# A change to a kernel

A Trainium2 kernel in raw Bass. Each change is traced through the code before it is run; then its result is given, and at the end why.

## The inputs

The reference program's inputs, by name, type and shape:

~~~text
L0_attn_hidden: float32 [16, 256, 128]
L0_attn_W_ctrl: float32 [128, 864]
L0_attn_b_ctrl: float32 [864]
L0_attn_W_block: float32 [64, 2, 2]
L0_attn_qconv_w: float32 [128, 4]
L0_attn_kconv_w: float32 [128, 4]
L0_attn_vconv_w: float32 [128, 4]
L0_attn_rms_m_w: float32 [8]
L0_attn_rms_v_w: float32 [128]
L0_attn_W_out: float32 [256, 128]
L0_attn_b_out: float32 [128]
L0_ffn_w_gate: float32 [352, 128]
L0_ffn_w_up: float32 [352, 128]
L0_ffn_w_down: float32 [128, 352]
~~~

## The kernel

This version passes the check below. Parts that the changes do not touch are left out, as marked.

~~~python
import concourse.bass as bass
from concourse import mybir
from contextlib import ExitStack
NB, NT, D = 16, 256, 128
NH, HD = 16, 8
F = 352
TAPS = 4
CT = 32
EARLY = 10
NC = NT // CT
NM = CT // 2
NTOK = NB * CT
NG = NTOK // 128
# ... lines 14 to 20 left out
def build(nc, hidden, wcols, bcols, conv_rows, conv_cols, wblk, wffn_gate, wffn_up, wffn_down,
          wout, rmsm_col, rmsv_col, b_og, b_out, out, zscr, abscr, rscr):
    fp32, i32 = mybir.dt.float32, mybir.dt.int32
    ALU, ACT, AX = mybir.AluOpType, mybir.ActivationFunctionType, mybir.AxisListType
    MUL, ADD, SUB = ALU.mult, ALU.add, ALU.subtract
    with ExitStack() as ctx:
        def sb(name, shape):
            return ctx.enter_context(nc.sbuf_tensor(name, shape, fp32))
# ... lines 29 to 34 left out
        ident = sb("ident", [128, 128])
        ones_row = sb("ones_row", [1, 128])
        ones_col = sb("ones_col", [128, 1])
        eps = sb("eps", [128, 4])
        w_all = sb("w_all", [128, 928])
        W_UG, W_ANG, W_CAND, W_Q, W_AB, W_OG = 0, 128, 256, 384, 768, 800
# ... lines 41 to 55 left out
        NWQ = 6 * 128 + F
        HID = [sb(f"HID{p}", [128, NG * F]) for p in range(2)]
        HM = sb("HM", [128, NG * F])
        wq_src = HID[1][:, 0:NWQ]
        PQ = sb("PQ", [128, 2, NM, 128])
# ... lines 61 to 65 left out
        w_gu = sb("w_gu", [128, 2, F])
        w_dn = sb("w_dn", [128, 3, 128])
        X = sb("X", [128, NG, 128])
        XR = sb("XR", [128, NG, 128])
        XN = [sb(f"XN{p}", [128, NG, 128]) for p in range(2)]
# ... lines 71 to 76 left out
        SG = [sb(f"SG{i}", [128, F]) for i in range(2)]
        h_s = sb("h_s", [128, 4, NG * F // QB])
        HQT = [sb(f"HQT{i}", [128, 3, 128]) for i in range(2)]
        GT = [sb(f"GT{p}", [128, 512]) for p in range(2)]
        GL = sb("GL", [128, 512])
        GG = sb("GG", [128, 512])
        V2, SM = sb("V2", [128, 512]), sb("SM", [128, 512])
        v_s = sb("v_s", [128, 2, NG])
        XNT = [sb(f"XNT{p}", [128, NB, CT]) for p in range(2)]
        Z = sb("Z", [128, NZ, NTOK])
        AB = sb("AB", [32, NTOK])
        CAND, UPD, RET = sb("CAND", [128, 512]), sb("UPD", [128, 512]), sb("RET", [128, 512])
        YA, YN = sb("YA", [128, 512]), sb("YN", [128, 512])
        OC = sb("OC", [128, 2, NTOK])
        VSQ = V2
# ... lines 92 to 98 stand in the diff
        BC = [sb(f"BC{p}", [128, 2, 2, NM]) for p in range(2)]
        GA = [sb(f"GA{p}", [128, 2, NM]) for p in range(2)]
        A1B0 = sb("A1B0", [128, 2, NM])
        T1, T2 = sb("T1", [128, LO, NM]), sb("T2", [128, LO, NM])
        KH = [sb(f"KH{p}", [128, NM, 2, LO]) for p in range(2)]
        S = sb("S", [128, 2 * NM + 1, 2, HD, HD])
        MP = sb("MP", [128, 2, LO, HD])
        PD = sb("PD", [128, 2, 2, HD])
        DT = [sb(f"DT{p}", [128, NM, 2, LO]) for p in range(2)]
        OP = sb("OP", [128, 2, 128])
        OS = sb("OS", [128, 128])
        VP = sb("VP", [128, LO, 3])
# ... lines 111 to 117 stand in the diff
        XT_B, GATE_B, UP_B, HT_B, M_B, V_B = (bank(n) for n in ("XT_B", "GATE_B", "UP_B", "HT_B", "M_B", "V_B"))
# ... lines 119 to 124 stand in the diff
        x_in, xr_in, z_st, ro_st, oc_in, out_st = (sem(n) for n in (
            "x_loaded", "residual_loaded", "z_stored", "reads_stored", "outs_loaded", "out_stored"))
        lb_qkv, lb_in = two("relaid_qkv_loaded"), two("relaid_rest_loaded")
        ab_in, ab_st = two("alpha_beta_loaded"), sem("alpha_beta_stored")
        zq_st, vo_st, ov_in = sem("z_qkv_stored"), sem("vec_stored"), sem("vec_outs_loaded")
        names = ("ln_stats ln_aggr ln_std ln_rstd xn_ready pj_done pj_evac f_evac n_ready f_ready sc_ready "
                 "rc_done sq_ready ss_ready st_ready ri_ready prepb cq_ready reads_early prod pred delta outer osum state gs "
                 "vprod vec reads rd_red r_odd rsq rms_sum rms_sd rms_inv vsq fin_m fin_v vsd vinv v2 sm outsum out_ready "
                 "qxd qxp xq_tr xqt gu sg hmul qhd qhp ht_tr ht dn gl gg og gt").split()
        s = {n: sem(n) for n in names}
        block = ctx.enter_context(nc.Block())
        def num(ch):
            return 2 * ch[0] + ch[1]
        def move(ch, d):
            return ch[0] + (ch[1] + d) // 2, (ch[1] + d) % 2
        def past(value):
            return not isinstance(value, int) or value > 0
        def counts(eng, *values):
            return [x if isinstance(x, int) else eng.snap(eng.to_reg(x)) for x in values]
        def steps_of(eng, ch):
            start = num(ch) * CT if isinstance(ch[0], int) else (num(ch) * CT) % NT
            return bass.ds(start if isinstance(start, int) else eng.snap(eng.to_reg(start), min_val=0, max_val=NT - CT), CT)
        def run_chunks(eng, before, body, after):
# ... lines 148 to 150 left out
            with eng.Fori(1, NC // 2 - 1) as i:
                body((i, 0), None)
                body((i, 1), None)
            for c in (NC - 2, NC - 1):
                body((c // 2, c % 2), c)
            after()
        def has(c, d):
            return c is None or 0 <= c + d < NC
# ... lines 159 to 175 left out
        def heads(ap):
            return ap.rearrange("q (h i) m -> q h i m", i=HD)
        def coef(ap):
            return bcast(ap, 2, HD)
        def prepb_norm(eng, tt, ch):
# ... lines 181 to 185 left out
            if past(NM * (c - 1)):
                eng.wait_ge(s["state"], NM * (c - 1))
            if past(6 * (c - 2) + 4):
                eng.wait_ge(s["reads"], 6 * (c - 2) + 4)
            lb = LB[p][:, :, 0:2, :].rearrange("q (h i) n t -> q h i (n t)", i=HD)
            tt(QK[p][:, :, :, :].rearrange("q (h i) n t -> q h i (n t)", i=HD), lb,
                            bcast(sr[:, :, :], 2, HD), MUL).then_inc(s["prepb"], 1)
# ... lines 193 to 198 left out
        def prepb_pair(eng, tt, ch):
# ... lines 200 to 213 left out
            kh = KH[p][:, :, :, :].rearrange("q m x (h i) -> q x h i m", i=HD)
# ... lines 215 to 227 left out
        def _(sp):
# ... lines 229 to 256 left out
            def load_qkv(ch):
                (k, p), c = ch, num(ch)
                n_zq_st, n_state, n_vec, n_prepb = counts(sp, 16 * c + 16, NM * (c - 1), CT * (c - 1), 14 * (c - 1))
# ... lines 260 to 300 left out
            def before():
# ... lines 302 to 311 left out
                for n, w in enumerate((wffn_gate, wffn_up)):
                    for t in range(3):
                        r = min(128, F - 128 * t)
# ... lines 315 to 321 left out
            def body(ch, c):
                nxt, nxt2, prv, prv2 = move(ch, 1), move(ch, 2), move(ch, -1), move(ch, -2)
                if c == 0:
                    store_qkv(nxt)
                if has(c, 1):
                    load_qkv(nxt)
                if c == 0:
                    store_rest(nxt)
                if has(c, 1):
                    load_rest(nxt)
                if has(c, -2):
                    load_residual(prv2)
                if has(c, -1):
                    relay_vec(prv)
                if has(c, 2):
                    store_qkv(nxt2)
                if has(c, -1):
                    relay_reads(prv)
                if has(c, 2):
                    store_rest(nxt2)
            def after():
                last = (NC // 2 - 1, 1)
                load_residual((NC // 2 - 1, 0))
                relay_vec(last)
                relay_reads(last)
                store_out(sp, (NC // 2 - 1, 0), range(4))
                load_residual(last)
                store_out(sp, last, range(2, 4))
            run_chunks(sp, before, body, after)
        @block.gpsimd
        def _(pool):
# ... lines 353 to 356 left out
            def quant_round(xh, xm, sc, dsem, dval, psem, base, n):
                pool.wait_ge(dsem, dval)
                g.tensor_tensor(xh, xh, xm, ADD).then_inc(psem, 1)
# ... lines 360 to 377 left out
            def h_round(ch):
                c = num(ch)
                quant_round(HID[ch[1]][:, :], HM[:, :], None, s["qhd"], 6 * c + 6, s["qhp"], 4 * c, NG * F)
                g.tensor_tensor(HID[ch[1]][:, :].rearrange("q (n b) -> q n b", b=QB), HID[ch[1]][:, :].rearrange("q (n b) -> q n b", b=QB),
                                bcast(h_s[:, 1, :], 2, QB), MUL).then_inc(s["qhp"], 1)
            def state_slot(p, m):
                return 2 * NM if (p == 0 and m == 0) else NM * p + m
            def reads_times(ch, x, m0, m1, slot, done=s["reads"]):
                p, n = ch[1], m1 - m0
                q = (even if x == 0 else odd)(QK[p], 0)
                g.tensor_tensor(PQ[:, x, m0:m1, :].rearrange("q m (l j) -> q m l j", j=HD),
                                S[:, slot:slot + n].rearrange("q m h i j -> q m (h i) j"),
                                bcast(q[:, :, m0:m1].rearrange("q l m -> q m l"), 3, HD), MUL).then_inc(done, 1)
            def own_delta(ch, m0, m1, done, n):
                p = ch[1]
                g.tensor_tensor(TD[:, m0:m1, :].rearrange("q m (h j) -> q m h j", j=HD),
                                DT[p][:, m0:m1, 0, :].rearrange("q m (h j) -> q m h j", j=HD),
                                bcast(BC[p][:, 1, :, m0:m1].rearrange("q h m -> q m h"), 3, HD), MUL).then_inc(done, n)
            def reads_odd(ch):
                c, p = num(ch), ch[1]
                pool.wait_ge(s["state"], NM * c + NM)
                if past(2 * c):
                    pool.wait_ge(s["rd_red"], 2 * c)
                reads_times(ch, 1, 0, NM, NM * p + 1)
            def reads_even(ch):
                c, p = num(ch), ch[1]
                reads_times(ch, 0, 0, 1, state_slot(p, 0))
                reads_times(ch, 0, 1, NM, NM * p + 1)
                own_delta(ch, 0, NM, s["reads"], 1)
            def early_odd(ch):
                c, p = num(ch), ch[1]
                pool.wait_ge(s["state"], NM * c + EARLY)
                pool.wait_ge(s["rd_red"], 2 * c - 1)
                reads_times(ch, 1, 0, EARLY, NM * p + 1, s["reads_early"])
            def early_even(ch):
                c, p = num(ch), ch[1]
                pool.wait_ge(s["rd_red"], 2 * c)
                reads_times(ch, 0, 0, EARLY, NM * p, s["reads_early"])
                own_delta(ch, 0, EARLY, s["reads_early"], 1)
            def late_reads(ch):
                c, p = num(ch), ch[1]
                pool.wait_ge(s["state"], NM * c + NM)
                reads_times(ch, 1, EARLY, NM, NM * p + 1 + EARLY)
                reads_times(ch, 0, EARLY, NM, NM * p + EARLY)
                own_delta(ch, EARLY, NM, s["reads"], 2)
            def reads_norm(ch):
# ... lines 424 to 427 left out
                for x in range(2):
                    g.tensor_tensor(RO[p][:, :, x:CT:2].rearrange("q (h j) m -> q m h j", j=HD),
                                    R[:, x].rearrange("q m (h j) -> q m h j", j=HD),
                                    bcast(rq[:, x * 32:x * 32 + 32].rearrange("q (m h) -> q m h", h=2), 3, HD),
# ... lines 432 to 451 left out
            def finish(ch):
# ... lines 453 to 458 left out
                g.tensor_tensor(SM[:, :], SM[:, :], XR[:, :, :].rearrange("q g d -> q (g d)"), ADD)\
                    .then_inc(s["out_ready"], 1)
            def before():
                g.memset(wq_src[:, 0:768], 0.0).then_inc(cst, 1)
                g.memset(ident[:, :], 0.0).then_inc(cst, 1)
                g.memset(ones_row[:, :], 1.0).then_inc(cst, 1)
                g.memset(ones_col[:, :], 1.0).then_inc(cst, 1)
                g.memset(eps[:, 0:1], 1e-5).then_inc(cst, 1)
                g.memset(eps[:, 1:2], 1e-12).then_inc(cst, 1)
                g.memset(eps[:, 2:3], 1e-6).then_inc(cst, 1)
                g.memset(S[:, 2 * NM:2 * NM + 1], 0.0).then_inc(cst, 1)
# ... lines 470 to 475 left out
                g.affine_select(out=ident[:, :], in_=ident[:, :], compare_op=ALU.not_equal, fill=1.0, base=0,
# ... lines 477 to 482 left out
                g.tensor_tensor(wq_h[:, :], wq_h[:, :], wq_m[:, :], ADD).then_inc(cact, 1)
# ... lines 484 to 489 left out
            def body(ch, c):
                nxt, nxt2, prv, prv2 = move(ch, 1), move(ch, 2), move(ch, -1), move(ch, -2)
                if c == 0:
                    angle_rest(nxt)
                if has(c, -1):
                    reads_odd(prv)
                x_scaled(ch)
                x_round(ch)
                if c == 0:
                    ret_cand(nxt)
                if has(c, -1):
                    h_round(prv)
                if has(c, -1):
                    reads_even(prv)
                if has(c, 2):
                    angle_rest(nxt2)
                if has(c, 1):
                    prepb_norm(pool, g.tensor_tensor, nxt)
                if has(c, -2):
                    finish(prv2)
                if has(c, 1):
                    prepb_pair(pool, g.tensor_tensor, nxt)
                if c == NC - 1:
# ... lines 513 to 515 left out
                if has(c, -1):
                    reads_norm(prv)
                if has(c, 2):
                    ret_cand(nxt2)
                if c != NC - 1:
                    h_scaled(ch)
                if has(c, -1):
                    gates(prv)
            def after():
                last = (NC // 2 - 1, 1)
                late_reads(last)
                reads_norm(last)
                finish((NC // 2 - 1, 0))
                gates(last)
            run_chunks(pool, before, body, after)
        @block.scalar
        def _(act):
            a = nc.scalar
            def load_x(ch):
# ... lines 535 to 538 left out
                for l in range(4):
                    act.dma_start(X[l * CT:(l + 1) * CT, :, :], hid_g[l, steps, :, :]).then_inc(x_in, 16)
            def ln_sqrt(ch):
                c, p = num(ch), ch[1]
                act.wait_ge(s["ln_aggr"], NG * c + NG)
                a.activation(ln_sd[p][:, :, 0], ln_mv[p][:, :, 1], ACT.Sqrt, bias=eps[:, 0:1]).then_inc(s["ln_std"], 1)
            def ln_normal(ch):
# ... lines 546 to 551 left out
                for t in range(NG):
                    a.activation(XN[p][:, t, :], X[:, t, :], ACT.Identity, bias=ln_sd[p][:, t, 2:3],
# ... lines 554 to 561 left out
            def evac_qkv(ch, n, first=False):
# ... lines 563 to 569 left out
                if first:
                    t0 = TAPS - 1
                    for t in range(t0):
                        a.activation(dst[:, :, t], src[:, :, t], ACT.Silu, bias=conv_bias[:, n, TAPS - 1 - t:TAPS - t])
                a.activation(dst[:, :, t0:], src[:, :, t0:], ACT.Silu, bias=conv_bias[:, n, 0:1]).then_inc(s["pj_evac"], 1)
            def evac_cand(ch):
# ... lines 576 to 579 left out
                a.activation(CAND[:, :], PJ[0][:, :], ACT.Silu, bias=b_all[:, 2:3]).then_inc(s["pj_evac"], 1)
            def evac_ang(ch):
# ... lines 582 to 585 left out
                a.activation(YA[:, :], PJ[1][:, :], ACT.Identity, bias=ang_bias[:, :], scale=1.0 / TWO_PI)\
# ... lines 587 to 593 left out
            def evac_gates(ch):
# ... lines 595 to 600 left out
                a.activation(UPD[:, :], PJ[0][:, :], ACT.Sigmoid, bias=b_all[:, 0:1])
                a.activation(RET[:, :], PJ[0][:, :], ACT.Sigmoid, bias=neg_bug[:, :], scale=-1.0).then_inc(s["pj_evac"], 1)
# ... lines 603 to 605 left out
                a.activation(AB[:, :], PJ[1][0:32, :], ACT.Sigmoid, bias=b_all[0:32, 6:7]).then_inc(s["pj_evac"], 1)
# ... lines 607 to 611 left out
                a.activation(GT[p][:, :], M_B[:, :], ACT.Sigmoid).then_inc(s["gt"], 1)
            def squares(ch):
                (k, p), c = ch, num(ch)
                act.wait_ge(lb_qkv[p], 16 * k + 16)
                if past(c):
                    act.wait_ge(s["ss_ready"], c)
                if past(c - 2):
                    act.wait_ge(s["rms_sum"], c - 2)
                a.activation(SQ[:, :, :], LB[p][:, :, 0:2, :].rearrange("q l n t -> q l (n t)"), ACT.Square)\
                    .then_inc(s["sq_ready"], 1)
            def norms_sqrt(ch):
                c = num(ch)
# ... lines 624 to 630 stand in the diff
                if past(NG * c):
                    act.wait_ge(s["gu"], NG * c)
                a.activation(XQT[:, :], XT_B[:, :], ACT.Copy).then_inc(s["xqt"], 1)
            def silu_gate(ch, t):
                c = num(ch)
                act.wait_ge(s["gu"], NG * c + t + 1)
                if past(NG * c + t - 1):
                    act.wait_ge(s["hmul"], NG * c + t - 1)
                a.activation(SG[t % 2][:, :], GATE_B[:, 0:F], ACT.Silu).then_inc(s["sg"], 1)
            def copy_ht(ch, t):
                c = num(ch)
                act.wait_ge(s["ht_tr"], NG * c + t + 1)
# ... lines 643 to 645 left out
                a.activation(HQT[t % 2][0:F - 256, 2, :], HT_B[0:F - 256, 256:384], ACT.Copy).then_inc(s["ht"], 1)
# ... lines 647 to 658 left out
            def reads_square(ch, banks=R_B):
                c = num(ch)
                act.wait_ge(s["rd_red"], 2 * c + 2)
                if past(c):
                    act.wait_ge(s["rms_sum"], c)
                act.wait_ge(s["ss_ready"], min(c + 3, NC) if isinstance(c, int) else c + 3)
                a.activation(R[:, 0].rearrange("q m l -> q (m l)"), banks[0], ACT.Copy)
                a.activation(RS[:, 0:256], banks[0], ACT.Square, scale=HD ** -0.5)
                act.wait_ge(s["r_odd"], c + 1)
                a.activation(RS[:, 256:512], R[:, 1].rearrange("q m l -> q (m l)"), ACT.Square, scale=HD ** -0.5)\
                    .then_inc(s["rsq"], 1)
            def reads_sqrt(ch):
                c = num(ch)
# ... lines 672 to 678 stand in the diff
                act.wait_ge(s["sm"], c + 1)
                a.activation(VSQ[:, :], OC[:, 1, :], ACT.Square, scale=D ** -0.5).then_inc(s["vsq"], 1)
            def vec_sqrt(ch):
                c = num(ch)
                act.wait_ge(s["fin_v"], c + 1)
                a.activation(v_s[:, 0, :], VV, ACT.Sqrt, bias=eps[:, 2:3]).then_inc(s["vsd"], 1)
            def vec_scale(ch):
                c = num(ch)
                act.wait_ge(s["vinv"], c + 1)
                act.wait_ge(s["sm"], c + 1)
                for t in range(NG):
                    ins = a.activation(V2[:, t * 128:(t + 1) * 128], V_B[:, t * 128:(t + 1) * 128], ACT.Copy,
                                       scale=v_s[:, 1, t:t + 1])
                ins.then_inc(s["v2"], 1)
            def before():
# ... lines 694 to 720 left out
                for n in range(2):
                    act.wait_ge(wt_tr, n + 1)
                    a.activation(w_gu[:, n, :], (GATE_B, UP_B)[n][:, 0:F], ACT.Copy).then_inc(wt_ev, 1)
                act.wait_ge(wt_tr, 3)
                a.activation(w_dn[:, 0:2, :], XT_B[:, 0:256].rearrange("q (n d) -> q n d", d=128), ACT.Copy)
                a.activation(w_dn[0:F - 256, 2, :], XT_B[0:F - 256, 256:384], ACT.Copy).then_inc(wt_ev, 1)
            def body(ch, c):
                nxt, nxt2, prv, prv2 = move(ch, 1), move(ch, 2), move(ch, -1), move(ch, -2)
                if c == 0:
                    sine(nxt)
                    evac_gates(nxt)
                if has(c, 2):
                    ln_sqrt(nxt2)
                    ln_normal(nxt2)
                if has(c, 1):
                    squares(nxt)
                if has(c, -1):
# ... lines 738 to 746 stand in the diff
                if has(c, 3):
                    load_x(move(ch, 3))
                silu_gate(ch, 0)
                if has(c, -2):
                    vec_square(prv2)
                    vec_sqrt(prv2)
                    vec_scale(prv2)
                if has(c, 2):
                    evac_qkv(nxt2, 0)
                silu_gate(ch, 1)
                if has(c, 2):
# ... lines 758 to 761 left out
                if has(c, -1):
                    reads_square(prv)
# ... lines 764 to 766 left out
                if has(c, -1):
                    reads_sqrt(prv)
                if has(c, 2):
                    evac_gates(nxt2)
                if has(c, -1):
                    for t in range(NG):
                        copy_ht(prv, t)
                    silu_down(prv)
                if has(c, -2):
                    store_out(act, prv2, range(4))
                if has(c, 1):
                    out_gate(nxt)
                if c == NC - 1:
                    vec_square(prv)
                    vec_sqrt(prv)
            def after():
                last, last2 = (NC // 2 - 1, 1), (NC // 2 - 1, 0)
                reads_odd(last, R_LAST)
                vec_scale(last2)
                reads_square(last, R_LAST)
                reads_sqrt(last)
                for t in range(NG):
                    copy_ht(last, t)
                    if t == 1:
                        vec_square(last)
                silu_down(last)
                vec_sqrt(last)
                vec_scale(last)
                store_out(act, last, range(2))
                act.wait_ge(out_st, 64 * NC + 64)
            run_chunks(act, before, body, after)
        @block.vector
        def _(dve):
            v = nc.vector
            def ln_stats(ch):
                (k, p), c = ch, num(ch)
                dve.wait_ge(x_in, 64 * c + 64)
                for t in range(NG):
                    v.bn_stats(ln_st[p][:, t, :], X[:, t, :]).then_inc(s["ln_stats"], 1)
# ... lines 806 to 816 left out
            def quant_scale(src, q, ds, base):
                v.tensor_reduce(q[:, 0, :], src.rearrange("q (n b) -> q n b", b=QB), AX.X, ALU.max,
# ... lines 819 to 850 left out
            def h_round(ch):
                (k, p), c = ch, num(ch)
                for n, (op, factor) in enumerate(((ADD, HM[:, :]), (SUB, HM[:, :]), (MUL, bcast(h_s[:, 1, :], 2, QB)))):
                    dve.wait_ge(s["qhd"], 6 * c + 6)
                    dve.wait_ge(s["qhp"], 4 * c + 1 + n)
                    h = HID[p][:, :]
                    if op is MUL:
                        h = h.rearrange("q (n b) -> q n b", b=QB)
                    v.tensor_tensor(h, h, factor, op).then_inc(s["qhp"], 1)
            def h_mul(ch, t):
                c = num(ch)
                dve.wait_ge(s["sg"], NG * c + t + 1)
# ... lines 863 to 875 stand in the diff
                v.reciprocal(sr[:, :, :], sr[:, :, :]).then_inc(s["ri_ready"], 1)
            def pair_dots(ch):
                c = num(ch)
                dve.wait_ge(s["prepb"], 14 * c + 3)
                if past(14 * (c - 1) + 6):
                    dve.wait_ge(s["prepb"], 14 * (c - 1) + 6)
                v.tensor_reduce(CQ[:, :, :, :].rearrange("q x h m -> q (x h) m"),
                                PR[:, :, :, :].rearrange("q x (h i) m -> q (x h) m i", i=HD), AX.X, ADD)\
                    .then_inc(s["cq_ready"], 1)
            def angle_round(ch):
                c = num(ch)
                dve.wait_ge(s["pj_evac"], 8 * c + 2)
                if past(c):
                    dve.wait_ge(s["f_ready"], c)
                v.tensor_scalar(YN[:, :], YA[:, :], ROUND_INT, ROUND_INT, ADD, SUB).then_inc(s["n_ready"], 1)
            def rotations(ch):
                (k, p), c = ch, num(ch)
                dve.wait_ge(s["pj_evac"], 8 * c + 7)
                if past(16 * c):
                    dve.wait_ge(z_st, 16 * c)
# ... lines 896 to 908 stand in the diff
                v.reciprocal(rq[:, :], rq[:, :]).then_inc(s["rms_inv"], 1)
            def vec_inv(ch):
                c = num(ch)
                dve.wait_ge(s["vsd"], c + 1)
                v.reciprocal(v_s[:, 1, :], v_s[:, 0, :]).then_inc(s["vinv"], 1)
            def final_sum(ch):
                c = num(ch)
                dve.wait_ge(s["v2"], c + 1)
                dve.wait_ge(s["fin_m"], c + 1)
                dve.wait_ge(out_st, 64 * c + 64)
                v.tensor_tensor(SM[:, :], M_B[:, :], V2[:, :], ADD).then_inc(s["sm"], 1)
            def finish_last(ch):
# ... lines 921 to 926 left out
                v.tensor_tensor(SM[:, :], SM[:, :], XR[:, :, :].rearrange("q g d -> q (g d)"), ADD)\
                    .then_inc(s["out_ready"], 1)
            def vec_step(ch, t, part):
# ... lines 930 to 938 left out
                else:
                    dve.wait_ge(s["vprod"], n + 1)
                    v.tensor_reduce(VH[p][:, :, 0:2, t], VP[:, :, :].rearrange("q (g e) f -> q g e f", e=2), AX.X, ADD)\
                        .then_inc(s["vec"], 1)
            def pair_step(ch, m, fill):
                (k, p), c = ch, num(ch)
                n = NM * c + m
                qk, lb = QK[p], LB[p]
                slot = 2 * NM if (p == 0 and m == 0) else NM * p + m
# ... lines 948 to 951 left out
                v.tensor_tensor(MP[:, :, :, :], state, bcast(qk[:, :, 1, t0:t0 + 2].rearrange("q l t -> q t l"), 3, HD),
# ... lines 953 to 955 left out
                v.tensor_reduce(PD[:, :, :, :].rearrange("q x h j -> q (x h) j"),
                                MP[:, :, :, :].rearrange("q x (h i) j -> q (x h) j i", i=HD), AX.X, ADD)\
# ... lines 958 to 964 left out
                v.tensor_tensor(OP[:, :, :].rearrange("q x (h i j) -> q (x h) i j", i=HD, j=HD),
                                bcast(KH[p][:, m, :, :].rearrange("q x (h i) -> q (x h) i", i=HD), 3, HD),
                                bcast(DT[p][:, m, :, :].rearrange("q x (h j) -> q (x h) j", j=HD), 2, HD), MUL)\
# ... lines 968 to 970 left out
                v.tensor_tensor(OS[:, :], OP[:, 0, :], OP[:, 1, :], ADD).then_inc(s["osum"], 1)
                vec_step(ch, t0 + 1, 1)
                dve.wait_ge(s["osum"], n + 1)
                if m == NM - 1:
                    if past(7 * (c - 1) + 3):
                        dve.wait_ge(s["reads"], 6 * (c - 1) + 3)
                for hl in range(2):
                    ins = v.scalar_tensor_tensor(S[:, NM * p + m + 1, hl].rearrange("q i j -> q (i j)"),
                                                 S[:, slot, hl].rearrange("q i j -> q (i j)"), GA[p][:, hl, m:m + 1],
                                                 OS[:, hl * 64:(hl + 1) * 64], MUL, ADD)
                ins.then_inc(s["state"], 1)
            def before():
# ... lines 983 to 987 left out
                v.tensor_scalar(ang_bias[0:64, :], b_all[0:64, 1:2], 1.0 / TWO_PI, 0.25, MUL, ADD)
# ... lines 989 to 994 left out
                for j in (2, 1, 0):
                    dve.wait_ge(cact_d, 3 - j)
                    v.tensor_tensor(tap_sum[:, :, j], tap_sum[:, :, j + 1], conv_col[:, :, j], ADD).then_inc(cact_d, 1)
# ... lines 998 to 1000 left out
                v.tensor_tensor(half[:, :], ident[:, 0:64], ident[:, 64:128], ADD).then_inc(cact_d, 1)
# ... lines 1002 to 1005 left out
                        v.tensor_scalar(w_rot[:, f, :, e], half[:, :], blk[:, f, e:e + 1], None, MUL)
                for n in range(2):
                    ins = v.tensor_scalar(w_os[:, n, :], w_o[:, n, :], rms_cols[:, n:n + 1], None, MUL)
                ins.then_inc(cv, 1)
                ln_stats((0, 1))
                dve.wait_ge(s["ln_stats"], 2 * NG)
                ln_aggregate((0, 1))
                ln_inverse((0, 1))
                angle_round((0, 0))
                dve.wait_ge(wf_in, 112)
                quant_scale(wq_src[:, :], wq_s, cvd, 0)
# ... lines 1017 to 1023 stand in the diff
                prepb_pair(dve, v.tensor_tensor, (0, 0))
            H_MUL = (6, 9, 10, 12)
            H_MUL_LAST = (5, 8, 9, 10)
            def body(ch, c):
                (k, p) = ch
                nxt, nxt2, prv, prv2 = move(ch, 1), move(ch, 2), move(ch, -1), move(ch, -2)
                end = c == NC - 1
                h_muls = H_MUL_LAST if end else H_MUL
                dve.wait_ge(lb_in[p], 16 * k + 16)
                def fill(m):
                    if c == 0:
                        if m == 0:
                            angle_round(nxt)
                        if m == 3:
                            rotations(nxt)
# ... lines 1039 to 1045 left out
                            ln_aggregate(nxt2)
                        if m == 1:
                            ln_inverse(nxt2)
                        if m == 5:
                            angle_round(nxt2)
                        if m == 14:
                            rotations(nxt2)
                    if m == 1:
                        x_magic(ch)
                    if has(c, -2):
                        if m == (6 if end else 7):
                            vec_inv(prv2)
# ... lines 1058 to 1066 stand in the diff
                    if m == 9 and has(c, 1):
                        pair_dots(nxt)
# ... lines 1069 to 1076 stand in the diff
                        h_magic(ch)
                dve.wait_ge(s["prepb"], 14 * num(ch) + 14)
                if past(16 * (num(ch) - 1)):
                    dve.wait_ge(vo_st, 16 * (num(ch) - 1))
                for m in range(NM):
                    pair_step(ch, m, fill)
            def after():
# ... lines 1084 to 1090 stand in the diff
                final_sum(last)
                finish_last(last)
            run_chunks(dve, before, body, after)
        @block.tensor
        def _(pe):
            mm, tr = nc.tensor.matmul, nc.tensor.transpose
            def turn(c, u):
                if u < 2:
                    if past(2 * c - 1 + u):
                        pe.wait_ge(s["f_evac"], 2 * c - 1 + u)
                else:
                    if past(8 * c + u - 1):
                        pe.wait_ge(s["pj_evac"], 8 * c + u - 1)
            TURNS = ((1, W_ANG), (2, W_CAND), (3, -1), (4, -1), (5, -1), (6, W_UG), (7, W_AB))
            def transpose_xn(ch):
# ... lines 1106 to 1108 left out
                for t in range(NG):
                    ins = tr(PJ[0][:, t * 128:(t + 1) * 128], XN[p][:, t, :], ident[:, :])
                ins.then_inc(s["pj_done"], 1)
            def project(ch, u, col, first=False):
# ... lines 1113 to 1116 left out
                if col < 0:
                    o = PJ[u % 2][:, :].rearrange("q (b t) -> q b t", t=CT)
                    mm(o, w_tap[:, u - 3, TAPS - 1, :], XNT[p][:, :, :], start=True, stop=False)
                    for j in range(TAPS - 1):
                        back, w = TAPS - 1 - j, w_tap[:, u - 3, j, :]
                        if not first:
                            mm(o[:, :, 0:back], w, XNT[1 - p][:, :, CT - back:], start=False, stop=False)
                        ins = mm(o[:, :, back:], w, XNT[p][:, :, 0:CT - back], start=False, stop=(j == TAPS - 2))
                else:
                    w = 32 if col == W_AB else 128
                    ins = mm(PJ[u % 2][0:w, :].rearrange("q (b t) -> q b t", t=CT), w_all[:, col:col + w],
                             XNT[p][:, :, :], start=True, stop=True)
                ins.then_inc(s["pj_done"], 1)
            def rotate(ch):
                c = num(ch)
                for f in range(2):
                    turn(c, 8 + f)
                    pe.wait_ge(s["sc_ready"], c + 1)
                    mm(PJ[f][:, :], w_rot[:, f].rearrange("q g e -> q (g e)"), YA[:, :], start=True, stop=True)\
                        .then_inc(s["pj_done"], 1)
            def transpose_xq(ch):
# ... lines 1138 to 1144 stand in the diff
            def reads_sum(ch, x):
                c = num(ch)
                if x == 0:
                    pe.wait_ge(s["xqt"], min(c + 2, NC) if isinstance(c, int) else c + 2)
                elif past(NG * c):
                    pe.wait_ge(s["ht"], NG * c)
                pe.wait_ge(s["reads"], 6 * c + (1 if x else 4))
                o = R_B[x]
                for i in range(HD):
                    pq = PQ[:, x].rearrange("q m (h i j) -> q m h i j", i=HD, j=HD)[:, :, :, i, :]
                    ins = mm(o.rearrange("q (m h j) -> q m h j", h=2, j=HD), ident[:, :], pq, start=(i == 0),
                             stop=(i == HD - 1 and x == 1))
                if x == 0:
                    ins = mm(o, ident[:, :], TD[:, :, :].rearrange("q m l -> q (m l)"), start=False, stop=True)
                ins.then_inc(s["rd_red"], 1)
            def reads_sum_last(ch, x, m0, m1):
                c = num(ch)
                if m0 == 0:
                    pe.wait_ge(s["f_evac"], 2 * NC)
                    pe.wait_ge(s["reads_early"], 1 if x else 3)
                else:
                    pe.wait_ge(s["reads"], 6 * c + (1 if x else 4))
                o = R_LAST[x][:, m0 * LO:m1 * LO]
                for i in range(HD):
                    pq = PQ[:, x, m0:m1].rearrange("q m (h i j) -> q m h i j", i=HD, j=HD)[:, :, :, i, :]
                    ins = mm(o.rearrange("q (m h j) -> q m h j", h=2, j=HD), ident[:, :], pq, start=(i == 0),
                             stop=(i == HD - 1 and x == 1))
                if x == 0:
# ... lines 1173 to 1181 stand in the diff
                if past(NG * c + t):
                    pe.wait_ge(s["hmul"], NG * c + t)
                mm(UP_B[:, 0:F], XQT[:, t * 128:(t + 1) * 128], w_gu[:, 1, :], start=True, stop=True)\
                    .then_inc(s["gu"], 1)
            def down(ch, t):
                c = num(ch)
                if t == 0:
                    pe.wait_ge(s["qhp"], 4 * c + 4)
                    if past(c):
                        pe.wait_ge(s["vsd"], c)
                    pe.wait_ge(s["r_odd"], min(c + 1, NC - 1) if isinstance(c, int) else c + 1)
                    if past(c):
                        pe.wait_ge(s["v2"], c)
                if t < NG:
                    if past(NG * c + t):
                        pe.wait_ge(s["ht"], NG * c + t)
                    for n in range(3):
                        w = min(128, F - 128 * n)
                        ins = tr(HT_B[0:w, n * 128:(n + 1) * 128], HID[ch[1]][:, t * F + 128 * n:t * F + 128 * n + w], ident[:, :])
                    ins.then_inc(s["ht_tr"], 1)
                if t > 0:
                    u = t - 1
                    pe.wait_ge(s["ht"], NG * c + u + 1)
                    for n in range(3):
                        w = min(128, F - 128 * n)
                        ins = mm(V_B[:, u * 128:(u + 1) * 128], HQT[u % 2][0:w, n, :], w_dn[0:w, n, :],
                                 start=(n == 0), stop=(n == 2))
                    ins.then_inc(s["dn"], 1)
            def out_gate(ch):
# ... lines 1211 to 1213 left out
                for t in range(NG):
                    o = M_B[:, t * 128:(t + 1) * 128]
                    mm(o, ones_row[:, :], bog_row[:, :], start=True, stop=False)
                    ins = mm(o, XNT[p][:, 4 * t:4 * t + 4, :].rearrange("q b t -> q (b t)"), w_all[:, W_OG:W_OG + 128], start=False, stop=True)
                ins.then_inc(s["og"], 1)
            def final_reads(ch):
                c = num(ch)
                pe.wait_ge(oc_in, 16 * c + 16)
                pe.wait_ge(s["gt"], min(c + 3, NC) if isinstance(c, int) else c + 3)
                for t in range(NG):
                    o = M_B[:, t * 128:(t + 1) * 128]
                    mm(o, ones_row[:, :], bout_row[:, :], start=True, stop=False)
                    ins = mm(o, OC[:, 0, t * 128:(t + 1) * 128], w_os[:, 0, :], start=False, stop=True)
                ins.then_inc(s["fin_m"], 1)
            def final_vec(ch):
# ... lines 1229 to 1231 left out
                pe.wait_ge(s["r_odd"], min(c + 2, NC - 1) if isinstance(c, int) else c + 2)
                pe.wait_ge(s["ht"], NG * (c + 1))
                for t in range(NG):
                    mm(V_B[:, t * 128:(t + 1) * 128], OC[:, 1, t * 128:(t + 1) * 128], w_os[:, 1, :], start=True, stop=True)
                for t in range(NG):
                    ins = mm(VV[:, t:t + 1], VSQ[:, t * 128:(t + 1) * 128], ones_col[:, :], start=True, stop=True)
                ins.then_inc(s["fin_v"], 1)
            def before():
                pe.wait_ge(cst, 12)
                transpose_xn((0, 0))
                pe.wait_ge(w_in, 32)
                for u, col in TURNS:
                    if u == 3:
                        pe.wait_ge(cv, 2)
                    project((0, 0), u, col, first=True)
                rotate((0, 0))
# ... lines 1248 to 1256 stand in the diff
                        ins = tr((GATE_B, UP_B)[n][:, 128 * t:128 * t + w],
                                 wq_src[0:w, (3 * n + t) * 128:(3 * n + t + 1) * 128], ident[0:w, 0:w])
                    ins.then_inc(wt_tr, 1)
                for t in range(3):
                    w = min(128, F - 128 * t)
                    ins = tr(XT_B[0:w, 128 * t:128 * t + 128], wq_src[:, 768 + 128 * t:768 + 128 * t + w], ident[:, :])
                ins.then_inc(wt_tr, 1)
            def body(ch, c):
                nxt, nxt2, prv, prv2 = move(ch, 1), move(ch, 2), move(ch, -1), move(ch, -2)
                if c == 0:
                    project(nxt, 6, W_UG)
                    project(nxt, 7, W_AB)
                    rotate(nxt)
                    pe.wait_ge(wt_ev, 3)
                if has(c, -1):
# ... lines 1272 to 1277 stand in the diff
                    project(nxt2, *TURNS[1])
                gate_up(ch, 0)
                if has(c, -2):
                    final_reads(prv2)
                    final_vec(prv2)
                for t in range(1, NG):
                    if has(c, 2):
                        project(nxt2, *TURNS[1 + t])
# ... lines 1286 to 1291 stand in the diff
                if has(c, 1):
                    out_gate(nxt)
                if c == NC - 1:
                    reads_sum_last(ch, 1, 0, EARLY)
                if has(c, -1):
                    down(prv, 0)
                    down(prv, 1)
                if has(c, 2):
                    rotate(nxt2)
                if has(c, -1):
                    for t in range(2, NG + 1):
                        down(prv, t)
                if c == NC - 1:
                    reads_sum_last(ch, 0, 0, EARLY)
                    final_vec(prv)
            def after():
# ... lines 1308 to 1313 stand in the diff
                    down(last, t)
                final_vec(last)
                pe.wait_ge(s["sm"], NC)
                final_reads(last)
            run_chunks(pe, before, body, after)
def kernel(**inputs):
    import numpy as np
    import concourse.bacc as bacc
    from concourse.bass_utils import run_bass_kernel_spmd as run
    pre = "L0_attn_"
    x = np.ascontiguousarray(inputs[pre + "hidden"])
    W, b = np.asarray(inputs[pre + "W_ctrl"]), np.asarray(inputs[pre + "b_ctrl"])
# ... lines 1326 to 1359 left out
~~~

## The check

Each version is built for the chip and then run in the instruction-level simulator with its race detector on. The run must end, and the outputs must be finite and agree with the reference within bounds. A version can fail by a data race, a semaphore race, a deadlock, NaN or inf, wrong values, a read of memory that it has not written, or a refusal by the build. The simulator fills memory that was never written with NaN and refuses most reads of bytes that still belong to an earlier tile.

## Change 1, to the kernel above

~~~diff
--- before.py
+++ after.py
@@ -92,7 +92,7 @@
         LB = [sb(f"LB{p}", [128, LO, NZ, CT]) for p in range(2)]
         ABL = [sb(f"ABL{p}", [128, 4, CT]) for p in range(2)]
         SQ = sb("SQ", [128, LO, 2 * CT])
-        ss, sr = sb("ss", [128, 2, 2 * CT]), sb("sr", [128, 2, 2 * CT])
+        sr = sb("sr", [128, 2, 2 * CT])
         QK = [sb(f"QK{p}", [128, LO, 2, CT]) for p in range(2)]
         PR = sb("PR", [128, 2, LO, NM])
         CQ = sb("CQ", [128, 2, 2, NM])
@@ -111,7 +111,7 @@
         R = sb("R", [128, 2, NM, LO])
         TD = sb("TD", [128, NM, LO])
         RS = SQ[:, :, :].rearrange("q l t -> q (l t)")[:, 0:2 * NM * LO]
-        rm, rq = sb("rm", [128, 64]), sb("rq", [128, 64])
+        rq = sb("rq", [128, 64])
         RO = [sb(f"RO{p}", [128, LO, CT]) for p in range(2)]
         VH = [sb(f"VH{p}", [128, HH, 3, CT]) for p in range(2)]
         PJ = [bank("PJ0"), bank("PJ1")]
@@ -119,6 +119,8 @@
         R_B = [XT_B[:, 0:256], HT_B[:, 0:256]]
         R_LAST = [PJ[0][:, 0:256], PJ[1][:, 0:256]]
         VV = HT_B[:, 400:400 + NG]
+        SS = GATE_B[:, F:F + 4 * CT]
+        RM = XT_B[:, 256:256 + 4 * NM]
         w_in, wc_in, wf_in, cst, cv, cvd, cact, cact_d, wt_tr, wt_ev = (sem(n) for n in (
             "weights_loaded", "conv_weights_loaded", "ffn_weights_loaded", "consts_set", "weights_ready", "weights_scaled", "weights_rounded", "setup_steps",
             "wt_transposed", "wt_copied"))
@@ -624,7 +626,7 @@
                 act.wait_ge(s["ss_ready"], c + 1)
                 if past(14 * (c - 1) + 1):
                     act.wait_ge(s["prepb"], 14 * (c - 1) + 1)
-                a.activation(sr[:, :, :], ss[:, :, :], ACT.Sqrt, bias=eps[:, 1:2]).then_inc(s["st_ready"], 1)
+                a.activation(sr[:, :, :].rearrange("q h t -> q (h t)"), SS, ACT.Sqrt, bias=eps[:, 1:2]).then_inc(s["st_ready"], 1)
             def copy_xqt(ch):
                 c = num(ch)
                 act.wait_ge(s["xq_tr"], c + 1)
@@ -672,7 +674,7 @@
                 act.wait_ge(s["rms_sum"], c + 1)
                 if past(6 * c):
                     act.wait_ge(s["reads"], 6 * c)
-                a.activation(rq[:, :], rm[:, :], ACT.Sqrt, bias=eps[:, 2:3]).then_inc(s["rms_sd"], 1)
+                a.activation(rq[:, :], RM, ACT.Sqrt, bias=eps[:, 2:3]).then_inc(s["rms_sd"], 1)
             def vec_square(ch):
                 (k, p), c = ch, num(ch)
                 act.wait_ge(ov_in, 16 * c + 16)
@@ -738,9 +740,9 @@
                     reads_odd(prv)
                 if has(c, 2):
                     copy_xnt(nxt2)
-                copy_xqt(ch)
                 if has(c, 1):
                     norms_sqrt(nxt)
+                copy_xqt(ch)
                 if has(c, 2):
                     evac_ang(nxt2)
                     evac_cand(nxt2)
@@ -863,13 +865,6 @@
                 if past(NG * (c - 1)):
                     dve.wait_ge(s["ht_tr"], NG * (c - 1))
                 v.tensor_tensor(HID[ch[1]][:, t * F:(t + 1) * F], SG[t % 2][:, :], UP_B[:, 0:F], MUL).then_inc(s["hmul"], 1)
-            def sumsq(ch):
-                c = num(ch)
-                dve.wait_ge(s["sq_ready"], c + 1)
-                if past(c):
-                    dve.wait_ge(s["st_ready"], c)
-                v.tensor_reduce(ss[:, :, :], SQ[:, :, :].rearrange("q (h i) t -> q h t i", i=HD), AX.X, ADD)\
-                    .then_inc(s["ss_ready"], 1)
             def inv_norms(ch):
                 c = num(ch)
                 dve.wait_ge(s["st_ready"], c + 1)
@@ -896,13 +891,6 @@
                 for f in range(2):
                     dve.wait_ge(s["pj_done"], 10 * c + 9 + f)
                     v.tensor_tensor(Z[:, 3 + f, :], PJ[f][:, :], UPD[:, :], MUL).then_inc(s["f_evac"], 1)
-            def reads_meansq(ch):
-                c = num(ch)
-                dve.wait_ge(s["rsq"], c + 1)
-                if past(c):
-                    dve.wait_ge(s["rms_sd"], c)
-                v.tensor_reduce(rm[:, :], RS[:, :].rearrange("q (n j) -> q n j", j=HD), AX.X, ADD)\
-                    .then_inc(s["rms_sum"], 1)
             def reads_inv(ch):
                 c = num(ch)
                 dve.wait_ge(s["rms_sd"], c + 1)
@@ -1017,7 +1005,6 @@
                 dve.wait_ge(cact, 1)
                 quant_magic(wq_h[:, :], wq_m[:, :], cvd, 0)
                 rotations((0, 0))
-                sumsq((0, 0))
                 inv_norms((0, 0))
                 prepb_norm(dve, v.tensor_tensor, (0, 0))
                 pair_dots((0, 0))
@@ -1058,9 +1045,7 @@
                         if m == (7 if end else 8):
                             final_sum(prv2)
                     if has(c, 1):
-                        if m == (4 if c == 0 else 3):
-                            sumsq(nxt)
-                        if m == (7 if c == 0 else 5):
+                        if m == (7 if c == 0 else 4):
                             inv_norms(nxt)
                     if m in h_muls:
                         h_mul(ch, h_muls.index(m))
@@ -1069,8 +1054,6 @@
                     if m == (12 if end else 13):
                         h_scale(ch)
                     if has(c, -1):
-                        if m == 11:
-                            reads_meansq(prv)
                         if m == 13:
                             reads_inv(prv)
                     if m == (14 if end else 15):
@@ -1084,7 +1067,6 @@
                 last, last2 = (NC // 2 - 1, 1), (NC // 2 - 1, 0)
                 h_round(last)
                 vec_inv(last2)
-                reads_meansq(last)
                 reads_inv(last)
                 final_sum(last2)
                 vec_inv(last)
@@ -1138,7 +1120,7 @@
                 c = num(ch)
                 pe.wait_ge(s["qxp"], 4 * c + 4)
                 if past(c - 1):
-                    pe.wait_ge(s["rsq"], c - 1)
+                    pe.wait_ge(s["rms_sd"], c - 1)
                 for t in range(NG):
                     ins = tr(XT_B[:, t * 128:(t + 1) * 128], XH[:, t * 128:(t + 1) * 128], ident[:, :])
                 ins.then_inc(s["xq_tr"], 1)
@@ -1173,9 +1155,32 @@
                     ins = mm(o, ident[:, :], TD[:, m0:m1, :].rearrange("q m l -> q (m l)"), start=False, stop=True)
                 if m1 == NM:
                     ins.then_inc(s["rd_red"], 1)
+            def sumsq(ch):
+                c = num(ch)
+                pe.wait_ge(s["sq_ready"], c + 1)
+                if past(c):
+                    pe.wait_ge(s["st_ready"], c)
+                if past(c - 1):
+                    pe.wait_ge(s["sg"], NG * (c - 1))
+                for i in range(HD):
+                    ins = mm(SS.rearrange("q (h t) -> q h t", h=2), ident[:, :],
+                             SQ[:, :, :].rearrange("q (h i) t -> q h i t", i=HD)[:, :, i, :],
+                             start=(i == 0), stop=(i == HD - 1))
+                ins.then_inc(s["ss_ready"], 1)
+            def reads_meansq(ch):
+                c = num(ch)
+                pe.wait_ge(s["rsq"], c + 1)
+                if past(c):
+                    pe.wait_ge(s["rms_sd"], c)
+                for j in range(HD):
+                    ins = mm(RM, ident[:, :], RS[:, :].rearrange("q (n j) -> q n j", j=HD)[:, :, j],
+                             start=(j == 0), stop=(j == HD - 1))
+                ins.then_inc(s["rms_sum"], 1)
             def gate_up(ch, t):
                 c = num(ch)
                 pe.wait_ge(s["xqt"], c + 1)
+                if t == 0:
+                    pe.wait_ge(s["st_ready"], min(c + 2, NC) if isinstance(c, int) else c + 2)
                 if past(NG * c + t):
                     pe.wait_ge(s["sg"], NG * c + t)
                 mm(GATE_B[:, 0:F], XQT[:, t * 128:(t + 1) * 128], w_gu[:, 0, :], start=True, stop=True)
@@ -1248,9 +1253,12 @@
                 pe.wait_ge(wc_in, 128)
                 out_gate((0, 0))
                 transpose_xn((0, 1))
-                for u, col in TURNS[0:5]:
+                for n, (u, col) in enumerate(TURNS[0:5]):
                     project((0, 1), u, col)
+                    if n == 2:
+                        sumsq((0, 0))
                 pe.wait_ge(cact, 4)
+                pe.wait_ge(s["st_ready"], 1)
                 for n in range(2):
                     for t in range(3):
                         w = min(128, F - 128 * t)
@@ -1272,6 +1280,8 @@
                     reads_sum(prv, 1)
                 if has(c, 2):
                     transpose_xn(nxt2)
+                if has(c, 1):
+                    sumsq(nxt)
                 transpose_xq(ch)
                 if has(c, 2):
                     project(nxt2, *TURNS[0])
@@ -1286,6 +1296,8 @@
                     gate_up(ch, t)
                     if t == (3 if c == NC - 1 else 2) and has(c, -1):
                         reads_sum(prv, 0)
+                if has(c, -1):
+                    reads_meansq(prv)
                 if has(c, 2):
                     project(nxt2, *TURNS[5])
                     project(nxt2, *TURNS[6])
@@ -1308,6 +1320,7 @@
                 last = (NC // 2 - 1, 1)
                 for x in (1, 0):
                     reads_sum_last(last, x, EARLY, NM)
+                reads_meansq(last)
                 pe.wait_ge(s["sm"], NC - 1)
                 final_reads((NC // 2 - 1, 0))
                 for t in range(NG + 1):
~~~

### Trace

1. The diff in order.
- `ss` (128 columns) is dropped and `sr` is kept.
- `rm` (64 columns) is dropped and `rq` is kept.
- `SS = GATE_B[:, F:F + 4 * CT]` is columns 352..479. `RM = XT_B[:, 256:256 + 4 * NM]` is columns 256..319.
- `norms_sqrt` reads SS and `reads_sqrt` reads RM. On ACT, `norms_sqrt(nxt)` now precedes `copy_xqt(ch)`.
- The DVE functions `sumsq` and `reads_meansq` and their calls go. `inv_norms(nxt)` moves from m=5 to m=4.
- `transpose_xq` waits on `rms_sd` instead of `rsq`, with the same count c-1.
- PE gains `sumsq` (eight matmuls, `ss_ready`) and `reads_meansq` (eight matmuls, `rms_sum`). `gate_up(ch,0)` waits `st_ready` >= c+2.
- PE setup gains `sumsq((0,0))` after the third projection and a wait `st_ready` >= 1. The body gains `sumsq(nxt)` before `transpose_xq` and `reads_meansq(prv)` after the gate loop. `after` gains `reads_meansq(last)`.

2. Shapes. For each i, SQ viewed as `q h i t` gives [128, 2, 64], and SS viewed with h=2 is [128, 2, 64]. Summing over i in 0..7 is the old reduce. RS viewed as `q (n j)` with n=64 gives [128, 64] for each j, and RM is [128, 64]. Column 479 is inside a 512-column bank. The moving operand is SBUF fp32, the output is PSUM fp32, and ScalarE may read PSUM. `ident` is 128x128. All are legal, with no partition step past dim 0. SS and RM are defined after the line that creates their banks.

3. Accumulation bits. The Trainium skill's PSUM page says a first matmul clears the written bits of the whole bank over the quadrants it touches. Does SS's `start` break an open group in GATE_B? Each gate matmul is a single `start=True, stop=True`, and the eight SS matmuls are consecutive with no GATE_B writer between. Does RM's `start` break R_B[0]? `reads_sum(prv, 0)` ends with its TD matmul at `stop=True` before `reads_meansq(prv)`. Only bits are cleared, and R_B[0] gets no further addition. Both close.

4. GATE_B bank, PE writes against ACT reads. In body c, `sumsq(nxt)` has chunk c+1, so it waits `sg` >= 4c: all four gates of chunk c-1 are read. At c=0 the guard `past(c - 1)` is false, but PE has passed `pe.wait_ge(wt_ev, 3)`, so the weight copies are done. At c=5 it waits sg>=20, the last of chunk 4. Next, `norms_sqrt(c+1)` reads SS while PE might start `gate_up(c,0)`. The new wait is `st_ready` >= c+2, exactly that sqrt. At c=7 (NC=8) the wait is min(9,8)=8, and the last `sumsq` ran in body 6. In setup, `pe.wait_ge(s["st_ready"], 1)` precedes the transposes into GATE_B. SS overwrite is also held by `st_ready` >= c. Closed.

5. XT_B bank. `reads_meansq(prv)` waits `rsq` = prv+1. `rsq` is on the third Square, after the two ACT reads of `banks[0]`. The skill states ACT is strict FIFO, so those reads are over. The `copy_xqt(ch)` read is over because `reads_sum(prv,0)` earlier waited `xqt` >= c+1. After it, ACT reads RM. The next XT_B writer is `transpose_xq(c+1)`, waiting `rms_sd` >= c, which is `reads_sqrt` of chunk c-1. At c+1=2 the value is 1, which is chunk 0. At c+1=1 there is no wait and no RM has been written yet. This wait also implies the old `rsq` count, because the sqrt follows it. In `after`, R_LAST is in PJ, and RM has XT_B to itself, held by `rms_sd` >= 7. Closed.

6. SQ and its alias RS. `squares(x)` waits `ss_ready` >= x (PE's earlier read) and `rms_sum` >= x-2. In body c, x=c+1 needs chunks up to c-2, summed on PE in body c-1. `reads_square(prv)` waits `ss_ready` >= prv+3 = c+2, which is `sumsq(nxt)` of this body. Both semaphores now rise on the last matmul of their PE group. The skill says matmuls complete in order, so all eight reads are finished. Each semaphore keeps one incrementing engine and one increment per chunk.

7. Waits removed with the DVE blocks. DVE loses waits on `sq_ready` and `rsq`. `inv_norms` waits `st_ready` c+1, downstream of `ss_ready` and `sq_ready`. `reads_inv` waits `rms_sd` c+1, downstream of `rms_sum` and `rsq`. LB reuse in `load_qkv` goes through `prepb`, which follows `ri_ready`, the sqrt and the square. The chains remain.

8. Deadlock in the steady body. Does `sumsq(nxt)` block PE on something PE must do later? It needs ACT `squares(nxt)`, which follows `ln_normal(nxt2)`, fed by DVE at m=1. Its data was stored by the previous SP body. ACT then does `reads_odd(prv)` and `copy_xnt(nxt2)`, whose PE producers `reads_sum(prv,1)` and `transpose_xn(nxt2)` precede `sumsq`. Then `norms_sqrt(nxt)` comes before `copy_xqt(ch)`, matching PE's sumsq, transpose order. DVE `inv_norms` at m=4 needs none of DVE's later work. At c=0, PE needs `rotations(nxt)` at m=3 for the PJ turn, and `inv_norms` stays at m=7. `gate_up(c,0)` waits on a sqrt already ahead of `silu_gate` on ACT. Closed.

9. Deadlock around `reads_meansq(prv)`. PE reaches it after `gate_up(c,3)`, which needs the third `hmul`, at m=10 (m=9 in the last body). `reads_inv` is at m=13. ACT's `reads_square` needs `reads_sum(prv,0)`, earlier on PE even at t=3 in the last body. Nothing before the PE call needs `rms_sd` of prv. The omitted ACT lines 764-766 stand between square and sqrt; the remaining qkv evacuation and gate fit there, and both have PE producers in the loop before `reads_meansq`.

10. Tail. `reads_meansq(last)` waits `rsq` = 8. ACT gets there through `vec_scale(last2)`, needing DVE `vec_inv(last2)`. That needs `vec_sqrt(prv)` and `final_vec(prv)`, both in body 7. Its wait `sm` >= 7 might look circular. PE's `sm` >= NC-1 before `final_reads(NC-2)` and the `out_st` offset of 64 point to one initial count, so value 7 is `final_sum` of chunk 5, at m=7 of body 7. PE's later `final_reads` is not needed. DVE `reads_inv(last)` then precedes `final_sum(last2)`, whose PE work follows. Closed.

11. Setup. PE does projections u=1,2,3 of (0,1), then `sumsq((0,0))`, then u=4,5. ACT must run `squares((0,0))` without first evacuating u=4, and must evacuate what u=3 waits for before `norms_sqrt((0,0))`. Lines 694 to 720, which hold that order, are left out. What prints is that the weight copies come after them, so the new `st_ready` wait before the weight transposes does not by itself make a cycle. No fault is shown; this remains open.

12. Weighing. Banks, written bits, aliases and counts all close, and no value changes beyond fp32 summing order. The riskiest new access is SS in GATE_B, closed by the `st_ready` wait in `gate_up` and the `sg` wait in `sumsq`. The only residue is the unseen ACT setup order, which could give a hang. The forecast is a pass.

Verdict before the run: it passes the check (chance of passing: 85 in 100).

### Result

The version passed the check.

## Why change 1 passed

A near version failed with a data race:

~~~text
PsumBankConflict: PSUM bank conflict (core 0): PE WRITE(GATE_B) and the earlier Activation READ(GATE_B) both use PSUM bank 3, partitions 0-31, and nothing orders them: the earlier instruction is Activation instruction #67 and engine PE is only synchronized with Activation instructions through #66.
Prior Instruction I-1148 : ACT Activation wait:S[prepb]>=1 out=[dt.float32@sr_set:[[128, 128], [1, 128]]] in=[dt.float32@GATE_B_set+352:[[512, 128], [1, 128]], dt.float32@eps_set+1:[[4, 128], [1, 1]], 1, 0] func=ActivationFunctionType.Sqrt  update:S[st_ready]++1
[cut]
~~~

From that version to this one:

~~~diff
--- before.py
+++ after.py
@@ -121,5 +121,5 @@
         VV = HT_B[:, 400:400 + NG]
         SS = GATE_B[:, F:F + 4 * CT]
-        RM = UP_B[:, F:F + 4 * NM]
+        RM = XT_B[:, 256:256 + 4 * NM]
         w_in, wc_in, wf_in, cst, cv, cvd, cact, cact_d, wt_tr, wt_ev = (sem(n) for n in (
             "weights_loaded", "conv_weights_loaded", "ffn_weights_loaded", "consts_set", "weights_ready", "weights_scaled", "weights_rounded", "setup_steps",
@@ -741,7 +741,7 @@
                 if has(c, 2):
                     copy_xnt(nxt2)
-                copy_xqt(ch)
                 if has(c, 1):
                     norms_sqrt(nxt)
+                copy_xqt(ch)
                 if has(c, 2):
                     evac_ang(nxt2)
@@ -1121,5 +1121,5 @@
                 pe.wait_ge(s["qxp"], 4 * c + 4)
                 if past(c - 1):
-                    pe.wait_ge(s["rsq"], c - 1)
+                    pe.wait_ge(s["rms_sd"], c - 1)
                 for t in range(NG):
                     ins = tr(XT_B[:, t * 128:(t + 1) * 128], XH[:, t * 128:(t + 1) * 128], ident[:, :])
@@ -1161,4 +1161,6 @@
                 if past(c):
                     pe.wait_ge(s["st_ready"], c)
+                if past(c - 1):
+                    pe.wait_ge(s["sg"], NG * (c - 1))
                 for i in range(HD):
                     ins = mm(SS.rearrange("q (h t) -> q h t", h=2), ident[:, :],
@@ -1178,4 +1180,6 @@
                 c = num(ch)
                 pe.wait_ge(s["xqt"], c + 1)
+                if t == 0:
+                    pe.wait_ge(s["st_ready"], min(c + 2, NC) if isinstance(c, int) else c + 2)
                 if past(NG * c + t):
                     pe.wait_ge(s["sg"], NG * c + t)
@@ -1255,4 +1259,5 @@
                         sumsq((0, 0))
                 pe.wait_ge(cact, 4)
+                pe.wait_ge(s["st_ready"], 1)
                 for n in range(2):
                     for t in range(3):
~~~

The easiest place to break is GATE_B. `SS = GATE_B[:, F:F + 4 * CT]` puts the norm sums beside the gate product, so ScalarE reads columns 352 to 479 of a bank that TensorE soon writes at `GATE_B[:, 0:F]`. The PSUM page forbids two engines in one bank and quadrant at once, even on disjoint columns.

The near version shows the failure. Its message names a ScalarE Sqrt reading `GATE_B_set+352` after `wait:S[prepb]>=1`. Since `14 * (c - 1) + 1` is 1 only at c=1, that is `norms_sqrt` of chunk 1, issued in body 0. There it stood after `copy_xqt(ch)`, and the first gate matmul of `gate_up` in chunk 0 waited only for `xqt`, since its `sg` guard is false there. The PE write is likely the first gate matmul of chunk 0: PE was synchronized through #66, likely `copy_xqt`, and the Sqrt was #67.

The passing version puts `norms_sqrt(nxt)` before `copy_xqt(ch)` and adds `pe.wait_ge(s["st_ready"], min(c + 2, NC) ...)` at t == 0. That value is 2 in body 0, exactly this Sqrt. With the new ScalarE order the `xqt` wait covers it too, as that queue is strict FIFO. Either edit alone was not run.

In the other direction, the `sg` wait in `sumsq` orders the gate reads before SS is written, and `rms_sd` in `transpose_xq` protects RM in XT_B.

On a chip. No chip run of this version is shown, and a pass in the simulator leaves that open.

The trace in hindsight. The forecast was right. Step 4 decided it: it found the Sqrt against `gate_up(c,0)` and the `st_ready` count that orders them. Step 5 is false in "`rsq` is on the third Square": `reads_square` has one Copy and two Squares, and `rsq` is on the second Square, the third activation. Its conclusion stands, since both reads of `banks[0]` come earlier. Steps 9 and 11 rested on left-out ScalarE lines, and the `ri_ready` link in step 7 on left-out lines of `prepb_norm`. The pass settles the setup order left open in step 11 as far as the simulator's hang and race checks go.

To carry over. When a reduction moves into the spare columns of a PSUM bank that another engine reads, check every later TensorE write to that bank, at any column, for a wait that covers that read. A wait on an earlier ScalarE instruction does not cover a read issued after it.
